# A change to a kernel

A Trainium2 kernel in raw Bass. Each change is traced through the code before it is run; then its result is given, and at the end why.

## The inputs

From the reference program:

~~~python
kernel_name = 'mk_seq_postln_d1_jaxref_r8_d602ba'
_drawn_inputs = setup_inputs
def setup_inputs(seed: int=0):
    np.random.seed(seed)
    _w = jnp.asarray
    def _L0_attn_setup():
        import jax, jax.numpy as jnp
        import numpy as np
        DIM = 128
        N_HEADS = 16
        B, T = (2, 256)
        key = jax.random.key(seed)
        ks = jax.random.split(key, 9)
        s = 1.0 / np.sqrt(DIM)
        return {'x': jax.random.normal(ks[0], (B, T, DIM), dtype=jnp.float32), 'Wq': jax.random.normal(ks[1], (DIM, DIM), dtype=jnp.float32) * s, 'bq': jnp.zeros((DIM,), dtype=jnp.float32), 'Wk': jax.random.normal(ks[2], (DIM, DIM), dtype=jnp.float32) * s, 'bk': jnp.zeros((DIM,), dtype=jnp.float32), 'Wv': jax.random.normal(ks[3], (DIM, DIM), dtype=jnp.float32) * s, 'bv': jnp.zeros((DIM,), dtype=jnp.float32), 'Wo': jax.random.normal(ks[4], (DIM, DIM), dtype=jnp.float32) * s, 'bo': jnp.zeros((DIM,), dtype=jnp.float32)}
    _L0_attn_in = _L0_attn_setup()
    def _L0_ffn_setup():
        import jax, jax.numpy as jnp
        import numpy as np
        B, S, D, E, F = (2, 128, 128, 14, 256)
        key = jax.random.key(seed)
        k0, k1, k2, k3 = jax.random.split(key, 4)
        h = jax.random.normal(k0, (B, S, D), jnp.float32)
        gate_w = jax.random.normal(k1, (E, D), jnp.float32) * 0.02
        w1 = jax.random.normal(k2, (E, D, F), jnp.float32) * (1.0 / np.sqrt(D).astype(np.float32))
        b1 = jnp.zeros((E, F), jnp.float32)
        w2 = jax.random.normal(k3, (E, F, D), jnp.float32) * (1.0 / np.sqrt(F).astype(np.float32))
        b2 = jnp.zeros((E, D), jnp.float32)
        return {'h': h, 'gate_w': gate_w, 'w1': w1, 'b1': b1, 'w2': w2, 'b2': b2}
    _L0_ffn_in = _L0_ffn_setup()
    _d = {'L0_attn_x': _L0_attn_in['x'], 'L0_attn_Wq': _L0_attn_in['Wq'], 'L0_attn_bq': _L0_attn_in['bq'], 'L0_attn_Wk': _L0_attn_in['Wk'], 'L0_attn_bk': _L0_attn_in['bk'], 'L0_attn_Wv': _L0_attn_in['Wv'], 'L0_attn_bv': _L0_attn_in['bv'], 'L0_attn_Wo': _L0_attn_in['Wo'], 'L0_attn_bo': _L0_attn_in['bo'], 'L0_ffn_gate_w': _L0_ffn_in['gate_w'], 'L0_ffn_w1': _L0_ffn_in['w1'], 'L0_ffn_b1': _L0_ffn_in['b1'], 'L0_ffn_w2': _L0_ffn_in['w2'], 'L0_ffn_b2': _L0_ffn_in['b2']}
    _x0 = _d['L0_attn_x']
    _d['L0_attn_x'] = jax.random.normal(jax.random.fold_in(jax.random.key(seed), 1), (8, 512, 128), dtype=_x0.dtype)
    del _x0
    return _d
def setup_inputs(seed=0):
    import zlib
    import numpy as np
    out = dict(_drawn_inputs(seed))
    spreads = {'L0_attn_bq': (0.0, 0.63),
     'L0_attn_bk': (0.0, 0.8),
     'L0_attn_bv': (0.0, 0.1),
     'L0_attn_bo': (0.0, 0.1),
     'L0_ffn_b1': (0.0, 0.348),
     'L0_ffn_b2': (0.0, 0.1)}
    factors = {}
    for name, (base, spread) in spreads.items():
        noise = np.random.default_rng([zlib.crc32(name.encode()), seed]).standard_normal(out[name].shape)
        drawn = base * np.exp(spread * noise) if base else spread * noise
        out[name] = jnp.asarray(drawn.astype(out[name].dtype))
    for name, factor in factors.items():
        out[name] = (out[name] * factor).astype(out[name].dtype)
    return out
~~~

## The kernel

This version passes the check below. Parts that the changes do not touch are left out, as marked.

~~~python
from contextlib import ExitStack
import concourse.bass as bass
from concourse import mybir
ALU = mybir.AluOpType
ACT = mybir.ActivationFunctionType
AX = mybir.AxisListType
F32 = mybir.dt.float32
# ... lines 8 to 13 stand in the diff
    H = 16
    HD = D // H
    NQ = T // P
    NG = H // 4
    E, _, F = w1.shape
    FC = F // P
    NTOK = B * T
    TILES = NTOK // P
    TOPK = 2
# ... lines 23 to 36 left out
    FULL = 32
# ... lines 38 to 40 left out
    SCALE = 1.0 / float(D) ** 0.5
    EPS = 1e-5
    NEG = -1e30
    NBANK = 10
    NUNIT = 5
    EB = NQ * E
    with ExitStack() as ctx:
        def sb(name, shape, dt=F32):
            return ctx.enter_context(nc.sbuf_tensor(name, shape, dt))
# ... lines 50 to 62 left out
        DG = D + E
# ... lines 64 to 72 left out
        PER = NQ * TOPK * D
        side = sb("side", [P, 3 * PER])
        part = {n: side[:, T // 2 * at:T // 2 * (at + 1)].bitcast(BF16)
# ... lines 76 to 89 left out
        onT_sb = sb("onT_sb", [P, T])
        xb = sb("xb", [P, NQ, DG])
        xbo = sb("xbo", [P, NQ, DG])
# ... lines 93 to 111 stand in the diff
        rank = sb("rank", [P, NQ, E])
        nxt = sb("nxt", [P, E])
        reg0 = sb("reg0", [P, E])
# ... lines 115 to 117 left out
        lgm = sb("lgm", [P, TILES * E])
        dm = sb("dm", [P, TILES])
# ... lines 120 to 141 left out
        PICK = 8
# ... lines 143 to 150 left out
        def fin_o(q):
            home = vst[:].rearrange("p i h w -> p (i h w)") if q < 3 else \
                side[:] if q < KNOWN else experts[:].rearrange("p e f -> p (e f)")
            at = (q % 3) * PER
# ... lines 155 to 170 left out
        S = {n: sem(n) for n in """
            wk_loaded wq_loaded bk_loaded bq_loaded weights_loaded experts_loaded bias_placed tab_T
            picks_ready picked stacked_act stacked_dve
            idents_ready masks_ready iota_ready const_ready scratch_src scratch_set
            st_zeroed xT_loaded xTv_loaded x_loaded xbo_ready
            q_parts k_parts q_left k_left q_stored k_stored m_split m_turned
# ... lines 177 to 186 left out
        ITEMS = ("ot", "q", "k", "va", "vb", "on", "woa", "wob", "rk")
        filled = {n: sem(n + "_filled") for n in ITEMS if n not in ("ot", "on")}
        drained = {n: sem(n + "_drained") for n in ITEMS if n not in ("q", "k")}
# ... lines 190 to 193 left out
        out_stored = sem("out_stored")
        qk_loaded = [sem(f"qk_loaded_{c}") for c in range(NG)]
# ... lines 196 to 202 stand in the diff
        TWO = 2 * STRIP
        UNIT_PARTS = ([(7, 0)], [(6, 0), (0, 7 * TWO)], [(5, 0), (1, 6 * TWO)], [(4, 0), (2, 5 * TWO)], [(3, 0)])
# ... lines 205 to 207 left out
        PV_EXPS = {0: 7, 1: 9, 3: 9, 2: 10}
        OT_AT = (0, 8, -1)
# ... lines 210 to 237 stand in the diff
            return LINKS_POOL * min(b, KNOWN) + 2 * max(b - KNOWN, 0)
        def closing(b):
# ... lines 240 to 247 stand in the diff
            if item == "m":
                bb, cc = ahead(b, c, 1)
                return bb, cc, bb * NG + cc
            bb = b + {"q": 1, "k": 2, "va": 0, "vb": 0}.get(item, -1)
# ... lines 252 to 258 stand in the diff
                if n < 0:
                    n, bb = len(ORDER) - 1, bb - 1
                item = MISC[ORDER[n]]
                ob, _, count = owner(bb, ORDER[n][0], item)
                if live(ob):
                    return item, count + 1
# ... lines 265 to 268 left out
        def multiply(eng, c):
            first = HD * (c - 1)
            eng.tensor_tensor(o_sb[:, :, first:first + 2 * HD].rearrange("p n (two d) -> p n two d", two=2),
                              ov[:].rearrange("p n (two w) -> p n two w", two=2)[:, :, :, 0:HD],
                              rz[:].unsqueeze(3).to_broadcast([P, TB, 2, HD]), ALU.mult).then_inc(S["o_ready"], 1)
        def lookup(engine, row, top, j):
            at = j if j < FULL else j - FULL
# ... lines 276 to 284 left out
        def y_bank(j):
            return psum[:, 4 + (j % 2 if j < FULL else j % 4), 0:D]
        def lags(engine, j):
            return (1, 2) if j < TAIL_STEPS[engine] else (HLAG, YLAG)
        def late(engine, j, n):
            first = j - lags(engine, j)[n]
            return first if j < TAIL_STEPS[engine] or first >= TAIL_STEPS[engine] - (1, 2)[n] else -1
        TAIL = {
            "pe": {(0, 5): (0, 1), (0, 7): (2,), (0, 9): (3,), (1, 0): (4, 5), (1, 4): (6,),
                   (1, 6): (7, 8, 9, 10, 11)},
            "act": {(0, 5): (0, 1, 2, 3), (1, 0): (4, 5), (1, 4): (6, 7, 8), (2, 4): (9, 10), (3, 2): (11,)},
            "dve": {(0, 9): (4,), (1, 1): (5, 6), (1, 5): (7,), (1, 9): (8,), (2, 5): (9,), (2, 9): (10,),
                    (3, 3): (11,), (3, 7): (12,)}}
        DVE_AHEAD = 4
        SPREADS = ((0, 1), (2, 3), (4, 5))
        TAIL_STEPS = {"pe": 12, "act": 12, "dve": 13}
        TABLE_STEP = 13
        TAKE_STEP = 16
        OUT_AHEAD = 4
        OUT_FIRST = 9
# ... lines 305 to 310 stand in the diff
            h = g % 2
            at = {0: h * T, 1: 2 * T + h * T, 3: 2 * T + h * T + 3 * P, 2: 4 * T + h * 2 * P}[j]
            return at, T - P * j
        def pad_rows(eng, engine, first, end):
            eng.wait_ge(S["free_known"], 1)
            _, rows = nc.values_load_multi_w_load_instructions(
                first_free[0:1, first:end], engines=(engine,), min_val=0, max_val=DUMP,
                skip_runtime_bounds_check_because="a region holds every token and a tile more")
            for row in rows:
                eng.dma_start(xs_dram[bass.ds(row, P), :], pad[:]).then_inc(S["padded"], 16)
        block = ctx.enter_context(nc.Block())
        @block.sync
        def _(sp):
# ... lines 324 to 330 left out
            def load_weights():
                sp.dma_start(xTv_sb[:], xT[0]).then_inc(S["xTv_loaded"], 16)
                sp.dma_start(wv_sb[:, 0:D], WvT).then_inc(S["weights_loaded"], 16)
            def load_wo():
# ... lines 335 to 338 left out
                sp.dma_start(bo_bc[:, 0:D], bo.to_broadcast([P, D])).then_inc(S["wo_loaded"], 16)
# ... lines 340 to 487 left out
        def _(pool):
# ... lines 489 to 493 left out
            pool.affine_select(out=nident[:], in_=nident[:], compare_op=ALU.not_equal, fill=-1.0, base=0,
                               pattern=[[-1, P]], channel_multiplier=1).then_inc(S["masks_ready"], 1)
            done_picks = 2
            for n, rows in enumerate(PICKS):
                for r in rows:
                    pool.wait_ge(S["picks_ready"], done_picks)
                    pool.affine_select(out=picks[:, n, :], in_=picks[:, n, :], compare_op=ALU.not_equal, fill=1.0,
                                       base=-PICK - r, pattern=[[1, PICK + 2 * P]], channel_multiplier=-8
                                       ).then_inc(S["picks_ready"], 1)
                    done_picks += 1
            for row in (6, 7, 64 + 6, 64 + 7):
                pool.wait_ge(S["picks_ready"], done_picks)
                pool.affine_select(out=k_ones[:], in_=k_ones[:], compare_op=ALU.not_equal, fill=1.0, base=-row,
                                   pattern=[[1, 1]], channel_multiplier=1).then_inc(S["picks_ready"], 1)
# ... lines 508 to 512 left out
            pool.affine_select(out=ident[:], in_=ident[:], compare_op=ALU.not_equal, fill=1.0, base=0,
                               pattern=[[-1, P]], channel_multiplier=1).then_inc(S["idents_ready"], 1)
            pool.wait_ge(S["masks_ready"], 5)
            pool.affine_select(out=bmask[:], in_=bmask[:], compare_op=ALU.is_ge, fill=NEG, base=0,
                               pattern=[[0, 2], [-1, P]], channel_multiplier=1).then_inc(S["masks_ready"], 1)
            pool.affine_select(out=bident[:], in_=bident[:], compare_op=ALU.not_equal, fill=1.0, base=0,
# ... lines 519 to 525 stand in the diff
            pool.iota(slot[:], [[1, TOPK], [TOPK, NQ]], base=0, channel_multiplier=TOPK * NQ,
                      allow_small_or_imprecise_dtypes=True).then_inc(S["iota_ready"], 1)
            pool.iota(tile_no[:], [[0, 1]], base=0, channel_multiplier=1,
                      allow_small_or_imprecise_dtypes=True).then_inc(S["iota_ready"], 1)
            pool.memset(pad[:, 0:D], 0.0).then_inc(S["iota_ready"], 1)
            pool.iota(pad[:, D:ROW].bitcast(I32), [[0, ROW - D]], base=TOPK * NTOK,
                      channel_multiplier=1).then_inc(S["iota_ready"], 1)
            pool.iota(reg0[:], [[REG, E]], base=0, channel_multiplier=0,
                      allow_small_or_imprecise_dtypes=True).then_inc(S["iota_ready"], 1)
            pool.memset(mhalf[:], -0.5).then_inc(S["iota_ready"], 1)
            def reciprocal_spread(b):
                pool.wait_ge(S["aggr_ready"], NQ * (b + 1))
# ... lines 538 to 547 stand in the diff
                pool.tensor_tensor(placed[:], hot[:], rank[:].unsqueeze(1).to_broadcast([P, TOPK, NQ, E]), ALU.mult
                                   ).then_inc(link, 1)
                pool.wait_ge(link, n + 1)
                pool.tensor_tensor(placed[:, :, :, 0:7], placed[:, :, :, 0:7], placed[:, :, :, 7:E], ALU.add
                                   ).then_inc(link, 1)
                pool.wait_ge(link, n + 2)
                pool.tensor_tensor(placed[:, :, :, 0:3], placed[:, :, :, 0:3], placed[:, :, :, 3:6], ALU.add
                                   ).then_inc(link, 1)
                pool.wait_ge(link, n + 3)
                pool.tensor_tensor(placed[:, :, :, 0:1], placed[:, :, :, 0:1], placed[:, :, :, 1:2], ALU.add
                                   ).then_inc(link, 1)
                pool.tensor_tensor(placed[:, :, :, 2:3], placed[:, :, :, 2:3], placed[:, :, :, 6:7], ALU.add
                                   ).then_inc(link, 1)
                pool.wait_ge(link, n + 5)
                pool.tensor_tensor(posf[:].unsqueeze(3), placed[:, :, :, 0:1], placed[:, :, :, 2:3], ALU.add
                                   ).then_inc(link, 1)
                pool.wait_ge(link, n + LINKS_POOL)
                if not (b < 2):
                    pool.wait_ge(scattered[odd], (b - odd) * (NQ * TOPK * 8))
# ... lines 567 to 574 stand in the diff
                            if p == 1 and c == 0 and live(b - 1):
                                scale_output(b - 1, 3)
                            if p == 1 and c == 2 and not closing(b):
                                scale_output(b, 1)
                            if c == 1 and p == 1 and live(b - 1):
# ... lines 580 to 590 left out
                            if closing(b) and (c, p) == (2, 0):
                                place_ids(b - 1, 1 - odd)
                            if closing(b) and (c, p) in LAST["early"]:
                                send(b - 1, 1 - odd, LAST["early"][c, p])
                            if c == 0 and p == 0 and live(b - 1):
                                add_bias(b - 1)
                    if c == 0 and b == B:
# ... lines 598 to 604 stand in the diff
                        put_out(OUT_AHEAD, OUT_FIRST)
                    if c == 3 and b == B:
                        send(b - 1, 1 - odd, range(TOPK * NQ))
            def scale_output(b, c):
                pairs = (b * NG + c) // 2
                pool.wait_ge(S["rz_ready"], pairs + 1)
                if c == 1 and b > 0:
                    pool.wait_ge(drained["on"], b)
                multiply(pool, c)
            def add_bias(b):
                pool.wait_ge(S["x_loaded"], 16 * (b + 1))
                if not (b == 0):
                    pool.wait_ge(drained["wob"], b)
                else:
                    pool.wait_ge(S["bo_folded"], 1)
                pool.wait_ge(drained["vb"], b + 1)
                pool.tensor_tensor(xbo[:], xb[:], bo_bc[:].unsqueeze(1).to_broadcast([P, NQ, DG]),
                                   ALU.add).then_inc(S["xbo_ready"], 1)
            def place_ids(b, odd):
# ... lines 624 to 627 left out
                for k in range(TOPK):
                    pool.tensor_copy(x1s[odd][k][:, :, D:D + 1].bitcast(I32), slot[:, k, :].unsqueeze(2)
                                     ).then_inc(S["x1_ids"], 1)
                pool.wait_ge(S["x1_ids"], TOPK * (b + 1))
                pool.tensor_scalar(slot[:], slot[:], float(T * TOPK), None, ALU.add).then_inc(S["slot_ready"], 1)
            def send_rows(b, c, p, odd):
# ... lines 634 to 639 stand in the diff
                    pool.wait_ge(S["x1_ids"], TOPK * (b + 1))
                    pool.wait_ge(S["x1b_ready"], b + 1)
                for n in these:
                    k, i = n // NQ, n % NQ
                    pool.indirect_dma_start(
                        xs_dram, bass.IndirectOffsetOnAxis(pos[:, odd, k, i:i + 1], 0), x1s[odd][k][:, i, :], None,
                        bounds_check=DUMP - 1).then_inc(scattered[odd], 16)
# ... lines 647 to 655 left out
            def spread(n):
                these = SPREADS[n]
                at, count = these[0], len(these)
                pool.wait_ge(S["fin_moments"], 2 * NQ * (these[-1] + 1))
                rs, off, mv_of = (t[:, at:at + count] for t in (fin_rs, fin_off, fin_mv))
                pool.tensor_scalar(rs, mv_of[:, :, :, 1], EPS, None, ALU.add).then_inc(S["fin_terms"], 1)
                pool.tensor_scalar(off, mv_of[:, :, :, 0], -1.0, None, ALU.mult).then_inc(S["fin_terms"], 1)
# ... lines 663 to 666 left out
                pool.tensor_tensor(off, off, rs, ALU.mult).then_inc(S["fin_off"], 1)
# ... lines 668 to 670 left out
        def _(act):
            def exp_bank(b, c, k):
# ... lines 673 to 679 left out
                act.activation(probs[:, c % 2, p, kk * T:(kk + 1) * T], ps_t[:, k % 2, :], ACT.Exp,
                               scale=SCALE).then_inc(S["exp_done"], 1)
# ... lines 682 to 692 left out
            def keep_values(b, item):
                first = 0 if item == "va" else 2
                halves = ps_m[:, 0:2 * DG].rearrange("p (i w) -> p i w", i=2)
                act.wait_ge(filled[item], b + 1)
# ... lines 697 to 700 left out
                if item == "va" and not (b == 0):
                    act.wait_ge(S["xbo_ready"], b)
                act.activation(xb[:, first:first + 2, D:DG], halves[:, :, D:DG], ACT.Copy
                               ).then_inc(drained[item], 1)
            def layernorm_rows(b, rows, odd):
                if not (b < 2):
                    act.wait_ge(scattered[odd], (b - odd) * (NQ * TOPK * 8))
                    act.wait_ge(S["xr_copied"], 16 * (b - 1))
# ... lines 709 to 715 stand in the diff
                        item = MISC.get((c, k - 1) if k else (c - 1, NBANK - 1))
                        if item in ("va", "vb") and live(owner(b, c, item)[0]):
                            keep_values(owner(b, c, item)[0], item)
                        for name in ("q", "k"):
                            for n in (1, 2, 3):
                                if MISC.get((c, k - 1 - PART_STEP * (n - 1))) == name:
                                    ob = owner(b, c, name)[0]
                                    if live(ob) and not (ob == 0):
# ... lines 724 to 729 left out
                        if (c, k) == (LAST["copy"] if closing(b) else (3, 1)) and live(b - 1):
                            act.wait_ge(S["x1_ready"], NQ * b)
# ... lines 732 to 754 left out
            def step(j):
# ... lines 756 to 761 left out
                if tile_live(j):
# ... lines 763 to 765 left out
                    for ch in range(FC):
                        last = act.activation(hT_sb[:, j % RING, P * ch:P * ch + P], psum[:, 2 + j % 2, P * ch:P * ch + P],
# ... lines 768 to 774 stand in the diff
                q, k, i = n // (TOPK * NQ), n // NQ % TOPK, n % NQ
                act.activation(diag[:, q, k, i, :], ident[:], ACT.Copy,
                               scale=gw[:, 4 + k, q * NQ + i:q * NQ + i + 1]).then_inc(S["diag_ready"], 1)
# ... lines 778 to 784 left out
            def scale_rows(q, rows):
                for n in rows:
                    at = xr[:, q * T + P * n:q * T + P * n + P]
                    act.activation(at, at, ACT.Identity, bias=fin_off[:, q, n:n + 1], scale=fin_rs[:, q, n:n + 1]
                                   ).then_inc(S["fin_ready"], 1)
            for q in range(B - LEFT):
                act.wait_ge(S["fin_off"], 1 + [q in these for these in SPREADS].index(True))
# ... lines 792 to 798 left out
        def _(pe):
# ... lines 800 to 808 left out
            def score_unit(b, c, u):
# ... lines 810 to 820 left out
                for x in range(2):
# ... lines 822 to 829 left out
                    t, at = UNIT_PARTS[u][-1]
# ... lines 831 to 842 left out
            def score_bank(b, c, k):
# ... lines 844 to 849 left out
                for g in (2 * pair, 2 * pair + 1):
                    for j in range(NQ):
                        at, w = seg(g, j)
# ... lines 853 to 860 left out
            def pv(b, c, tiles):
# ... lines 862 to 870 left out
                for j in tiles:
                    for g in range(4):
                        at, w = seg(g, j)
# ... lines 874 to 893 left out
            def shared(b, c, k, item, odd):
                ob, oc, n = owner(b, c, item)
                if not live(ob) or (item in ("q", "k") and ob == 0):
                    return
                prev = before(b, c, k)
                if prev is not None and prev[0] in ("q", "k"):
                    pe.wait_ge(S[prev[0] + "_parts"], 3 * prev[1])
                elif prev is not None:
                    pe.wait_ge(drained[prev[0]], prev[1])
                if item in ("q", "k"):
                    if item == "k" and b == 0:
                        pe.wait_ge(S["bo_folded"], 1)
                    project(ob, item, ps_m)
                    return
                halves = ps_m[:, 0:2 * DG].rearrange("p (i w) -> p i w", i=2)
                if item in ("va", "vb"):
                    if ob == 0 and item == "va":
                        pe.wait_ge(S["weights_loaded"], 16)
                    pe.wait_ge(S["xTv_loaded"], 16 * (ob + 1))
                    for n in range(2):
                        i = n if item == "va" else n + 2
                        last = columns(halves[:, n, :], xTv_sb[:, P * i:P * i + P], wv_sb[:], start=True, stop=True)
                if item in ("woa", "wob"):
                    if closing(ob) and item == "woa":
                        pe.wait_ge(S["tables_ready"], 1)
                    pe.wait_ge(drained["on"], ob + 1)
                    for n in range(2):
                        i = n if item == "woa" else n + 2
                        last = columns(halves[:, n, :], onT_sb[:, P * i:P * i + P], wo_sb[:], start=True, stop=True)
                if item == "rk":
                    if ob == 0:
                        pe.wait_ge(S["const_ready"], 4)
                    pe.wait_ge(S["hot_ready"], ob + 1)
                    columns(ps_m[:, 0:EB], tri[:], hotb[:].rearrange("p i e -> p (i e)"), start=True, stop=False)
                    for i in range(NQ):
                        behind = NQ - i
                        last = columns(ps_m[:, E * (i + 1):EB + E].rearrange("p (n e) -> p n e", e=E), ones[:],
                                       hotb[:, i:i + 1, :].to_broadcast([P, behind, E]), start=False,
                                       stop=(i == NQ - 1))
                last.then_inc(filled[item], 1)
            def body(b, odd):
                for c in range(NG):
# ... lines 936 to 941 left out
                    waiting = (b, c) == (-1, 3)
                    if waiting:
                        shared(b, c, 2, "k", odd)
                    for k in range(NBANK):
# ... lines 946 to 950 left out
                        if k in pv_at and live(pb_):
# ... lines 952 to 954 left out
                        if b == B:
                            for j in TAIL["pe"].get((c, k), ()):
# ... lines 957 to 964 stand in the diff
                                    ob = owner(b, c, name)[0]
                                    if live(ob) and not (ob == 0):
                                        take_off(ob, name, n, ps_m)
            def turn_table(n):
                if n == 0:
                    pe.wait_ge(drained["rk"], B - 1)
                    pe.wait_ge(S["first_link"], FIRST_STEPS)
                else:
                    pe.wait_ge(drained["rk"], B)
# ... lines 974 to 979 left out
            def fold(part):
                if part == 0:
                    pe.wait_ge(drained["vb"], 1)
                    pe.wait_ge(S["wo_loaded"], 16 * 9)
                    pe.transpose(ps_m[:, 0:P], wo_sb[:, 0:D], ident[:])
                    pe.transpose(ps_m[:, P:2 * P], bo_bc[:, 0:D], ident[:]).then_inc(S["w_turned"], 1)
# ... lines 986 to 1092 left out
        def _(dve):
            def linker(s, base):
                n = [0]
                def link(ins):
# ... lines 1097 to 1157 left out
            def normalise(b, c, by_dve):
# ... lines 1159 to 1162 left out
                dve.transpose(ov[:].rearrange("p n w -> p (n w)"), ps_o).then_inc(drained["ot"], 1)
                dve.wait_ge(drained["ot"], pairs + 1)
                halves = ov[:].rearrange("p n (two w) -> p n two w", two=2)
                dve.reciprocal(rz[:].unsqueeze(3), halves[:, :, :, HD:HD + 1]).then_inc(S["rz_ready"], 1)
# ... lines 1167 to 1169 left out
            def turn_rows(b):
                if not (b == 0):
                    dve.wait_ge(filled["wob"], b)
                dve.wait_ge(S["o_ready"], NG // 2 * (b + 1))
                dve.transpose(onT_sb[:], o_sb[:].rearrange("p n w -> p (n w)")).then_inc(drained["on"], 1)
            def split_maxima(b, c):
# ... lines 1176 to 1179 left out
                dve.tensor_tensor(low, nmax[:, c, :], high, ALU.subtract).then_inc(S["m_split"], 1)
# ... lines 1181 to 1184 left out
            def last_ids():
# ... lines 1186 to 1188 left out
                for k in range(TOPK):
                    dve.tensor_copy(x1s[odd][k][:, :, D:D + 1].bitcast(I32), slot[:, k, :].unsqueeze(2)
                                    ).then_inc(S["x1_ids"], 1)
            def last_variance():
                dve.wait_ge(S["aggr_ready"], NQ * B)
# ... lines 1194 to 1200 stand in the diff
                dve.wait_ge(drained["wob"], B - 1)
                dve.wait_ge(drained["vb"], B)
                dve.tensor_tensor(xbo[:], xb[:], bo_bc[:].unsqueeze(1).to_broadcast([P, NQ, DG]),
                                  ALU.add).then_inc(S["xbo_ready"], 1)
            def statistics(b, rows):
                dve.wait_ge(drained["woa" if rows[0] == 0 else "wob"], b + 1)
                for i in rows:
                    dve.bn_stats(st[:, i, :], y[:, i, 0:D]).then_inc(S["stats_ready"], 1)
            def aggregates(b):
                for i in range(NQ):
                    dve.wait_ge(S["stats_ready"], NQ * b + i + 1)
                    dve.bn_aggr(mv[:, i, :], st[:, i, :]).then_inc(S["aggr_ready"], 1)
            def shared(b, c, item, odd):
                ob, oc, n = owner(b, c, item)
                if not live(ob):
                    return
                done = drained[item]
                if item in ("woa", "wob"):
                    first = 0 if item == "woa" else 2
                    halves = ps_m[:, 0:2 * DG].rearrange("p (i w) -> p i w", i=2)
# ... lines 1221 to 1226 stand in the diff
                    dve.wait_ge(filled["rk"], ob + 1)
                    dve.wait_ge(S["top_link"], NTOP * (ob + 1))
                    dve.tensor_tensor(rank[:], ps_m[:, 0:EB].rearrange("p (i e) -> p i e", i=NQ),
                                      nxt[:].unsqueeze(1).to_broadcast([P, NQ, E]), ALU.add
                                      ).then_inc(S["rank_link"], 1)
                    dve.wait_ge(S["rank_link"], ob + 1)
                    dve.tensor_tensor(nxt[:], nxt[:], ps_m[:, EB:EB + E], ALU.add).then_inc(done, 1)
# ... lines 1234 to 1284 stand in the diff
                rows_of, tiles_of = tabs[:, 0, :], tabs[:, 1, :]
                table(dve.tensor_scalar(rows_of, rows_of, 1.0 / P, last_part - 0.5 + 1.0 / 512, ALU.mult, ALU.add))
# ... lines 1287 to 1297 left out
            def first_table(part):
                tiles_of, upto, step_to = (tabs[:, n, :] for n in range(1, 4))
                if part == 0:
                    dve.wait_ge(S["iota_ready"], 8)
                    dve.wait_ge(drained["rk"], KNOWN)
# ... lines 1303 to 1385 left out
            def rank_part(b, part, odd):
                link, n = S["place_link"], placed_by(b)
                if part == 0:
                    dve.wait_ge(S["pos_ready"], b)
                    dve.wait_ge(drained["rk"], b + 1)
                    dve.tensor_tensor(placed[:], hot[:], rank[:].unsqueeze(1).to_broadcast([P, TOPK, NQ, E]), ALU.mult
                                      ).then_inc(link, 1)
                if part == 1:
                    dve.wait_ge(link, n + 1)
                    dve.tensor_reduce(posf[:], placed[:], AX.X, ALU.add).then_inc(link, 1)
                if part == 2:
                    dve.wait_ge(link, n + 2)
                    if not (b < 2):
                        dve.wait_ge(scattered[odd], (b - odd) * (NQ * TOPK * 8))
                    dve.tensor_copy(pos[:, odd, :, :], posf[:]).then_inc(S["pos_ready"], 1)
            def body(b, odd):
                for c in range(NG):
# ... lines 1403 to 1406 left out
                    for k in range(NBANK):
# ... lines 1408 to 1412 left out
                        if k == ot_at and live(ahead(b, c, back)[0]) and c % 2 == parity:
                            normalise(*ahead(b, c, back), b == B or closing(b) and c > 0)
                            if b == B:
                                turn_rows(b - 1)
                        if (c, k) == ON_AT and live(b) and live(b - 1):
# ... lines 1418 to 1426 stand in the diff
                            aggregates(b - 1)
                        if (c, k) == AGGR_AT and b == B:
                            last_variance()
                        if (c, k) == OFFSET_AT and b == B:
# ... lines 1431 to 1441 stand in the diff
                        if b == B:
                            for j in TAIL["dve"].get((c, k), ()):
# ... lines 1444 to 1451 stand in the diff
                        if closing(b) and (c, k) == TABLE_AT[3]:
                            take_table(0)
# ... lines 1454 to 1462 stand in the diff
                if j == TAKE_STEP:
                    take_table(1)
# ... lines 1465 to 1468 left out
            for q in range(B + 1):
# ... lines 1470 to 1483 left out
                if q < B:
                    dve.wait_ge(S["clipped"], q + 1)
                    dve.tensor_tensor(rows, rows, fin[:, q % FIN, :], ALU.add).then_inc(S["residual_dve"], 1)
            dve.wait_ge(S["fin_moments"], 2 * NQ * B)
            two = slice(B - LEFT, B)
            dve.tensor_scalar(fin_var[:], fin_mv[:, two, :, 1], 0.25, EPS / 4, ALU.mult, ALU.add).then_inc(S["fin_last"], 1)
            dve.wait_ge(S["fin_rooted"], 1)
            link = linker(S["fin_last"], 1)
# ... lines 1492 to 1529 left out
~~~

## The check

Each version is built for the chip and then run in the instruction-level simulator with its race detector on. The run must end, and the outputs must be finite and agree with the reference within bounds. A version can fail by a data race, a semaphore race, a deadlock, NaN or inf, wrong values, a read of memory that it has not written, or a refusal by the build. The simulator fills memory that was never written with NaN and refuses most reads of bytes that still belong to an earlier tile.

## Change 1, to the kernel above

~~~diff
--- before.py
+++ after.py
@@ -8,6 +8,7 @@
 F32R = mybir.dt.float32r
 BF16 = mybir.dt.bfloat16
 I32 = mybir.dt.int32
+U32 = mybir.dt.uint32
 def post_ln_attention_moe(nc, x, xT, WqT, bq, WkT, bk, WvT, bv, WoT, bo, gateT, w1, b1T, w2, b2, out):
     B, T, D = x.shape
     P = 128
@@ -93,19 +94,17 @@
         y = sb("y", [P, NQ, DG])
         st = sb("st", [P, NQ, 6])
         mv = sb("mv", [P, NQ, 2])
-        rstd = sb("rstd", [P, NQ])
+        rstd = sb("rstd", [P, TILES])
         vpe = sb("vpe", [P, NQ])
         mhalf = sb("mhalf", [P, NQ])
         moff = sb("moff", [P, NQ])
         x1s = [[sb(f"x1_{parity}_{choice}", [P, NQ, ROW]) for choice in ("first", "second")]
                for parity in ("even", "odd")]
         xr = sb("xr", [P, TILES * D])
-        rev = sb("rev", [P, NQ, E])
-        lg2 = sb("lg2", [P, NQ, E])
-        tmp = sb("tmp", [P, NQ, E])
-        tm1 = sb("tm1", [P, NQ, E])
-        top_v = sb("top_v", [P, TOPK, TILES])
-        top_i = sb("top_i", [P, TOPK, NQ])
+        column = sb("column", [P, NQ, E])
+        best = sb("best", [P, TILES, 8])
+        best_at = sb("best_at", [P, NQ, 8], U32)
+        top_v = sb("top_v", [P, TILES, TOPK])
         hot = sb("hot", [P, TOPK, NQ, E])
         placed = sb("placed", [P, TOPK, NQ, E])
         hotb = sb("hotb", [P, NQ, E], BF16)
@@ -196,7 +195,7 @@
         MISC = {
             (0, 2): "q", (0, 9): "va",
             (1, 1): "vb", (1, 3): "woa", (1, 5): "wob",
-            (3, 2): "k", (3, 9): "rk"}
+            (2, 4): "rk", (3, 2): "k"}
         PART_STEP = 2
         UNIT_AT = {1: 0, 3: 1, 5: 2, 7: 3, 9: 4}
         STRIP = 32
@@ -210,28 +209,26 @@
         ON_AT = (1, 1)
         OT_LAST = (1, 0, -2)
         FOLD_AT = {0: 0, 3: 1, 6: 2}
-        SHARED_AT = {(1, 4): "woa", (1, 6): "wob", (3, 9): "rk"}
+        SHARED_AT = {(1, 4): "woa", (1, 6): "wob", (2, 5): "rk"}
         STATS_AT = {(1, 5): (0, 1), (1, 7): (2, 3)}
         AGGR_AT = (1, 8)
         LOGITS_AT = (2, 2)
+        RANK_AT = (2, 6)
         LN_AT = {(2, 6): (0, 1), (2, 8): (2, 3)}
-        TOP_AT = {(2, 4): (0,), (2, 6): (1,), (2, 8): (2,), (3, 1): (3,), (3, 2): (4,), (3, 4): (5,), (3, 6): (6,)}
-        NTOP = 11
+        TOP_AT = {(1, 8): (0,), (2, 0): (1,), (2, 1): (2,), (2, 2): (3,), (2, 6): (4,)}
+        NTOP = 2 * NQ + 1
         LINKS_POOL = 6
         LAST = {
-            "misc": {**{at: item for at, item in MISC.items() if item != "rk"}, (2, 8): "rk"},
-            "shared": {**{at: item for at, item in SHARED_AT.items() if item != "rk"}, (2, 9): "rk"},
-            "top": {(2, 2): (0, 1, 2, 3, 4, 5), (2, 6): (6,)},
-            "rank": {(2, 9): (0, 1, 2)},
             "ln": {(2, 4): (0, 1), (2, 6): (2, 3)},
             "copy": (2, 8),
-            "scatter": {(0, 1): (0, 1), (1, 0): (2, 3, 4), (1, 1): (5, 6, 7)},
+            "scatter": {(0, 0): (2,), (0, 1): (3, 4), (1, 0): (5, 6), (1, 1): (7,)},
             "early": {(2, 1): range(TOPK * NQ)}}
-        TABLE_AT = ((2, 6), (3, 0), (3, 7), (3, 8))
+        TABLE_AT = ((2, 0), (3, 0), (3, 7), (3, 8))
         BIAS_AT = (0, 3)
         IDS_AT = (0, 4)
         OFFSET_AT = (2, 1)
-        SCATTER_AT = {(0, 1): (0, 1), (1, 0): (2,), (1, 1): (3,), (2, 0): (4, 5), (2, 1): (6, 7)}
+        SCATTER_NEXT = {(3, 1): (0, 1)}
+        SCATTER_AT = {(0, 0): (2,), (0, 1): (3,), (1, 0): (4,), (1, 1): (5,), (2, 0): (6,), (2, 1): (7,)}
         def live(b):
             return 0 <= b < B
         def placed_by(b):
@@ -240,8 +237,6 @@
             return b == B - 1
         def last_group(b, c):
             return closing(b) and c == NG - 1
-        def misc_of(b):
-            return LAST["misc"] if closing(b) else MISC
         def ahead(b, c, n):
             return b + (c + n) // NG, (c + n) % NG
         def owner(b, c, item):
@@ -252,7 +247,7 @@
             return bb, None, bb
         ORDER = sorted(MISC)
         def before(b, c, k):
-            n = ORDER.index((3, 9) if misc_of(b)[c, k] == "rk" else (c, k))
+            n = ORDER.index((c, k))
             bb = b
             for _ in range(3 * len(ORDER)):
                 n -= 1
@@ -305,6 +300,10 @@
         FIRST_STEPS = 17
         TAB_STEPS = 13
         DIAG_FROM = 14
+        def lg_of(b):
+            return lgm[:, b * EB:(b + 1) * EB].rearrange("p (i e) -> p i e", i=NQ)
+        def rstd_of(b):
+            return rstd[:, b * NQ:(b + 1) * NQ]
         def tile_live(j, count=NT):
             return 0 <= j < count
         def seg(g, j):
@@ -519,7 +518,7 @@
                                pattern=[[-1, P]], channel_multiplier=1).then_inc(S["masks_ready"], 1)
             pool.affine_select(out=tri[:], in_=tri[:], compare_op=ALU.is_gt, fill=0.0, base=0,
                                pattern=[[1, P]], channel_multiplier=-1).then_inc(S["masks_ready"], 1)
-            pool.iota(rev[:], [[0, NQ], [-1, E]], base=E, channel_multiplier=0,
+            pool.iota(column[:], [[0, NQ], [1, E]], base=0, channel_multiplier=0,
                       allow_small_or_imprecise_dtypes=True).then_inc(S["iota_ready"], 1)
             pool.iota(nxt[:], [[REG, E]], base=0, channel_multiplier=0,
                       allow_small_or_imprecise_dtypes=True).then_inc(S["iota_ready"], 1)
@@ -538,10 +537,12 @@
                 pool.tensor_scalar(vpe[:], mv[:, :, 1], EPS, None, ALU.add).then_inc(S["vpe_ready"], 1)
                 pool.tensor_scalar(moff[:], mv[:, :, 0], -1.0, None, ALU.mult).then_inc(S["moff_link"], 1)
                 pool.wait_ge(S["vpe_ready"], b + 1)
-                pool.tensor_tensor(rstd[:], vpe[:], mhalf[:], ALU.pow).then_inc(S["rstd_ready"], 1)
+                pool.tensor_tensor(rstd_of(b), vpe[:], mhalf[:], ALU.pow).then_inc(S["rstd_ready"], 1)
                 pool.wait_ge(S["rstd_ready"], b + 1)
                 pool.wait_ge(S["moff_link"], b + 1)
-                pool.tensor_tensor(moff[:], moff[:], rstd[:], ALU.mult).then_inc(S["moff_ready"], 1)
+                pool.tensor_tensor(moff[:], moff[:], rstd_of(b), ALU.mult).then_inc(S["moff_ready"], 1)
+                pool.tensor_tensor(lg_of(b), y[:, :, D:DG], rstd_of(b).unsqueeze(2).to_broadcast([P, NQ, E]), ALU.mult
+                                   ).then_inc(S["lg_link"], 1)
             def positions(b, odd):
                 pool.wait_ge(drained["rk"], b + 1)
                 link, n = S["place_link"], placed_by(b)
@@ -567,8 +568,8 @@
                 pool.tensor_copy(pos[:, odd, :, :], posf[:]).then_inc(S["pos_ready"], 1)
             def body(b, odd):
                 for c in range(NG):
-                    if c == 0 and live(b) and live(b - 2):
-                        positions(b - 2, odd)
+                    if c == 3 and live(b) and live(b - 1) and not closing(b):
+                        positions(b - 1, 1 - odd)
                     if live(b):
                         n = (b * NG + c) * NBANK
                         for p in range(2):
@@ -598,7 +599,7 @@
                         put_out(0, OUT_AHEAD)
                     if c == 1 and not live(b) and live(b - 1):
                         pool.wait_ge(S["vpe_ready"], b)
-                        pool.tensor_tensor(rstd[:], vpe[:], mhalf[:], ALU.pow).then_inc(S["rstd_ready"], 1)
+                        pool.tensor_tensor(rstd_of(b - 1), vpe[:], mhalf[:], ALU.pow).then_inc(S["rstd_ready"], 1)
                     if c == 2 and live(b) and live(b - 1) and not closing(b):
                         place_ids(b - 1, 1 - odd)
                     if c == 2 and b == B:
@@ -634,6 +635,8 @@
                 at = LAST["scatter"] if closing(b) else SCATTER_AT
                 if (c, p) in at and live(b - 2):
                     send(b - 2, odd, at[c, p])
+                if (c, p) in SCATTER_NEXT and live(b - 1) and not closing(b):
+                    send(b - 1, 1 - odd, SCATTER_NEXT[c, p])
             def send(b, odd, these):
                 if 0 in these:
                     pool.wait_ge(S["pos_ready"], b + 1)
@@ -709,7 +712,7 @@
                 act.wait_ge(S["moff_ready"], b + 1)
                 for i in rows:
                     act.activation(x1s[odd][0][:, i, 0:D], y[:, i, 0:D], ACT.Identity, bias=moff[:, i:i + 1],
-                                   scale=rstd[:, i:i + 1]).then_inc(S["x1_ready"], 1)
+                                   scale=rstd_of(b)[:, i:i + 1]).then_inc(S["x1_ready"], 1)
             def body(b, odd):
                 for c in range(NG):
                     for k in range(NBANK):
@@ -768,7 +771,7 @@
                                               ACT.Gelu, bias=expert(j)[:, B1_AT + ch:B1_AT + ch + 1])
                     last.then_inc(S["gelu_done"], 1)
             batches(body)
-            act.wait_ge(S["top_link"], NTOP * B + 2)
+            act.wait_ge(S["top_link"], NTOP * B + 3)
             act.activation(lgm[:], lgm[:], ACT.Exp).then_inc(S["gate_exp"], 1)
             act.activation(dm[:], dm[:], ACT.Exp).then_inc(S["gate_exp"], 1)
             def diagonal(n):
@@ -957,8 +960,8 @@
                                 step(j)
                         if closing(b) and (c, k) == TABLE_AT[2]:
                             turn_table(0)
-                        if (c, k) in misc_of(b) and not (waiting and misc_of(b)[c, k] == "k"):
-                            shared(b, c, k, misc_of(b)[c, k], odd)
+                        if (c, k) in MISC and not (waiting and MISC[c, k] == "k"):
+                            shared(b, c, k, MISC[c, k], odd)
                         for name in ("q", "k"):
                             for n in (1, 2):
                                 if MISC.get((c, k - PART_STEP * n)) == name:
@@ -1194,7 +1197,7 @@
                 dve.tensor_scalar(vpe[:], mv[:, :, 1], EPS, None, ALU.add).then_inc(S["vpe_ready"], 1)
             def last_offset():
                 dve.wait_ge(S["rstd_ready"], B)
-                dve.scalar_tensor_tensor(out=moff[:], in0=mv[:, :, 0], scalar=-1.0, in1=rstd[:], op0=ALU.mult,
+                dve.scalar_tensor_tensor(out=moff[:], in0=mv[:, :, 0], scalar=-1.0, in1=rstd_of(B - 1), op0=ALU.mult,
                                          op1=ALU.mult).then_inc(S["moff_ready"], 1)
             def last_bias():
                 dve.wait_ge(S["x_loaded"], 16 * B)
@@ -1221,6 +1224,8 @@
                     dve.wait_ge(filled[item], ob + 1)
                     if item == "woa":
                         dve.wait_ge(S["xbo_ready"], ob + 1)
+                        if not (ob == 0):
+                            dve.wait_ge(S["lg_link"], ob)
                     dve.tensor_tensor(y[:, first:first + 2, :], halves, xbo[:, first:first + 2, :], ALU.add
                                       ).then_inc(done, 1)
                 if item == "rk":
@@ -1234,51 +1239,41 @@
             def logits(b):
                 dve.wait_ge(drained["wob"], b + 1)
                 dve.wait_ge(S["rstd_ready"], b + 1)
-                dve.tensor_tensor(lg_of(b), y[:, :, D:DG], bc(rstd[:]), ALU.mult).then_inc(S["lg_link"], 1)
-            def lg_of(b):
-                return lgm[:, bass.ds(b * EB, EB)].rearrange("p (i e) -> p i e", i=NQ)
-            def top_of(b, k):
-                return top_v[:, k, bass.ds(b * NQ, NQ)]
+                dve.tensor_tensor(lg_of(b), y[:, :, D:DG], bc(rstd_of(b)), ALU.mult).then_inc(S["lg_link"], 1)
             def bc(a):
                 return a.unsqueeze(2).to_broadcast([P, NQ, E])
             def top_wait(b, n):
                 dve.wait_ge(S["top_link"], NTOP * b + n)
             def top_part(b, part):
                 link = S["top_link"]
-                if part in (0, 3):
-                    k, cur, n = (0, lg_of(b), 0) if part == 0 else (1, lg2[:], 6)
-                    if part == 0:
-                        dve.wait_ge(S["lg_link"], b + 1)
-                    else:
-                        top_wait(b, n)
-                    dve.tensor_reduce(top_of(b, k), cur, AX.X, ALU.max).then_inc(link, 1)
-                    top_wait(b, n + 1)
-                    dve.tensor_tensor(tmp[:], cur, bc(top_of(b, k)), ALU.is_equal).then_inc(link, 1)
-                if part in (1, 4):
-                    k, n = (0, 2) if part == 1 else (1, 8)
-                    top_wait(b, n)
-                    dve.tensor_tensor(tm1[:], tmp[:], rev[:], ALU.mult).then_inc(link, 1)
-                    top_wait(b, n + 1)
-                    dve.tensor_reduce(top_i[:, k, :], tm1[:], AX.X, ALU.max).then_inc(link, 1)
+                if part == 0:
+                    dve.wait_ge(drained["woa"], b + 1)
+                    dve.wait_ge(drained["wob"], b + 1)
+                    for i in range(NQ):
+                        dve.max(best[:, b * NQ + i, :], y[:, i, D:DG]).then_inc(link, 1)
+                if part == 1:
+                    for i in range(NQ):
+                        top_wait(b, i + 1)
+                        dve.max_index(best_at[:, i, :], best[:, b * NQ + i, :], y[:, i, D:DG]).then_inc(link, 1)
                 if part == 2:
-                    top_wait(b, 4)
+                    top_wait(b, 2 * NQ)
                     if not (b == 0):
                         dve.wait_ge(S["place_link"], placed_by(b - 1) + 1)
-                    dve.tensor_tensor(hot[:, 0], rev[:], bc(top_i[:, 0, :]), ALU.is_equal).then_inc(link, 1)
-                    top_wait(b, 5)
-                    dve.scalar_tensor_tensor(out=lg2[:], in0=hot[:, 0], scalar=-3e38, in1=lg_of(b), op0=ALU.mult,
-                                             op1=ALU.add).then_inc(link, 1)
-                if part == 5:
-                    top_wait(b, 10)
-                    dve.tensor_tensor(hot[:, 1], rev[:], bc(top_i[:, 1, :]), ALU.is_equal).then_inc(link, 1)
-                    top_wait(b, 11)
+                    dve.tensor_tensor(hot[:], column[:].unsqueeze(1).to_broadcast([P, TOPK, NQ, E]),
+                                      best_at[:, :, 0:TOPK].rearrange("p i k -> p k i").unsqueeze(3).to_broadcast(
+                                          [P, TOPK, NQ, E]), ALU.is_equal).then_inc(link, 1)
+                if part == 3:
+                    top_wait(b, NTOP)
                     dve.tensor_tensor(hotb[:], hot[:, 0], hot[:, 1], ALU.add).then_inc(S["hot_ready"], 1)
-                if part == 6 and b == B - 1:
-                    top_wait(b, 11)
+                if part == 4 and b == B - 1:
+                    dve.wait_ge(S["lg_link"], B)
+                    dve.tensor_tensor(top_v[:], best[:, :, 0:TOPK], rstd[:].unsqueeze(2).to_broadcast([P, TILES, TOPK]),
+                                      ALU.mult).then_inc(link, 1)
+                    top_wait(b, NTOP + 1)
                     every = lgm[:].rearrange("p (t e) -> p t e", e=E)
-                    dve.tensor_tensor(every, every, top_v[:, 0, :].unsqueeze(2).to_broadcast([P, TILES, E]),
+                    dve.tensor_tensor(every, every, top_v[:, :, 0:1].to_broadcast([P, TILES, E]),
                                       ALU.subtract).then_inc(link, 1)
-                    dve.tensor_tensor(dm[:], top_v[:, 1, :], top_v[:, 0, :], ALU.subtract).then_inc(link, 1)
+                    dve.tensor_tensor(dm[:], top_v[:, :, 1], top_v[:, :, 0], ALU.subtract).then_inc(link, 1)
             def counts():
                 return dve.tensor_tensor(tabs[:, 0, :], nxt[:], reg0[:], ALU.subtract)
             def tiles(table, last_part):
@@ -1418,9 +1413,8 @@
                             turn_rows(b - 1)
                         if (b, c) == (0, 2) and k - 1 in FOLD_AT:
                             fold(FOLD_AT[k - 1])
-                        shared_at = LAST["shared"] if closing(b) else SHARED_AT
-                        if (c, k) in shared_at:
-                            shared(b, c, shared_at[c, k], odd)
+                        if (c, k) in SHARED_AT:
+                            shared(b, c, SHARED_AT[c, k], odd)
                         if (c, k) in STATS_AT and live(b - 1):
                             statistics(b - 1, STATS_AT[c, k])
                         if (c, k) == AGGR_AT and live(b - 1):
@@ -1431,11 +1425,10 @@
                             last_offset()
                         if (c, k) == IDS_AT and b == B:
                             last_ids()
-                        if (c, k) == LOGITS_AT and live(b - 1):
+                        if (c, k) == LOGITS_AT and b == B:
                             logits(b - 1)
-                        top_at = LAST["top"] if closing(b) else TOP_AT
-                        if (c, k) in top_at and live(b - 1):
-                            for part in top_at[c, k]:
+                        if (c, k) in TOP_AT and live(b - 1):
+                            for part in TOP_AT[c, k]:
                                 top_part(b - 1, part)
                         if b == B and (c, k) == BIAS_AT:
                             last_bias()
@@ -1444,8 +1437,8 @@
                                 step(j)
                         if closing(b) and (c, k) == TABLE_AT[0]:
                             first_table(0)
-                        if closing(b) and (c, k) in LAST["rank"]:
-                            for n in LAST["rank"][c, k]:
+                        if (c, k) == RANK_AT and live(b - 1) and b >= B - 1:
+                            for n in range(3):
                                 rank_part(b - 1, n, 1 - odd)
                         if closing(b) and (c, k) == TABLE_AT[1]:
                             first_table(1)
@@ -1454,9 +1447,6 @@
                             for j in range(DVE_AHEAD):
                                 step(j)
                             first_table(2)
-                        if (c, k) == (3, 9) and b == B:
-                            for n in range(3):
-                                rank_part(b - 1, n, 1 - odd)
             batches(body)
             second_table()
             for j in range(TAIL_STEPS["dve"], NT + WR):
~~~

### Trace

1. Hunks in order.
- `U32` is added.
- `rstd` grows to [P,32]. `rev`, `lg2`, `tmp`, `tm1` and `top_i` go. `column`, `best` and `best_at` (U32) come. `top_v` becomes [P,32,2].
- `MISC`: `rk` moves (3,9)→(2,4). `SHARED_AT`: `rk` at (2,5). `RANK_AT` is (2,6). New `TOP_AT`, `NTOP` 11→9, trimmed `LAST`, `TABLE_AT[0]` at (2,0), new scatter tables.
- `misc_of` is removed and `before` simplified. `lg_of` moves up and `rstd_of` comes.
- Pool: `column` iota; the gate logits product, incrementing `lg_link`; `positions(b - 1)` at c==3; `SCATTER_NEXT`.
- ACT: per-batch `rstd` scale, final wait `NTOP * B + 3`.
- PE: `MISC` used directly.
- DVE: `lg_link` wait before `woa`, new `top_part`, `logits` only at b==B, `rank_part` at (2,6).

2. Sizes: B=8, NQ=4, TILES=32, E=14, EB=56. Words removed: 4·56+64+8=296. Words added: 56+256+32+64+28=436. Growth is 560 bytes per partition.

3. Top-2 counts. Part 0 issues four `dve.max`, part 1 four `dve.max_index`, part 2 one `hot` write, so 9 = `2 * NQ + 1`. For batch b the base is 9b. `max_index` i waits 9b+i+1, `hot` waits 9b+8, `hotb` waits 9b+9. At b=7 part 4 adds one (73), waits `NTOP + 1` → 63+10=73, then adds two to reach 75. ACT waits 9·8+3=75. Every count agrees.

4. Operands of the new instructions. `y[:, i, D:DG]` is 14 fp32 values in SBUF and the maximum output is 8 wide. `best_at` holds U32 indices. The `hot` compare has in1 `[1,2],[8,4],[0,14]`, three free dimensions. The Trainium skill describes `s3s3d3_tt` as three 3-D patterns and says the engine converts integer operands to fp32, exact below 2^24; indices 0..13 are exact. `hot` comes out in (k, i, e) order, as `rearrange("p i k -> p k i")` gives.

5. Are the values the same? Choosing on raw `y` instead of `y*rstd` keeps order, as `rstd` = (var+EPS)^-0.5 is positive. `top_v` is `best*rstd`, `lgm` is `y*rstd`, so the subtraction is consistent. `column` counts 0..13 against an index, replacing the reversed count. The values hold.

6. Is `y` written before Pool reads its gate columns? `reciprocal_spread` waits `aggr_ready` NQ*(b+1). The aggregates wait `stats_ready`, whose instructions wait `drained` of `woa` and `wob`, so all four rows are finished. Is the next overwrite held? `dve.wait_ge(S["lg_link"], ob)`: for ob=1 it needs 1, batch 0's Pool product; for ob=7 it needs 7, batches 0..6. The `wob` write follows that wait on the same queue. For DVE's own reads, `hot` waited for all `max_index` completions, which read `y`, before the next batch. Closed by the `lg_link` wait.

7. `lg_link` has two producers. Pool gives batches 0..6 provided `reciprocal_spread(b-1)` is called while b is live; its call lies in lines left out, but its context is under `live(b)`. DVE gives batch 7 in `logits` at b==B. DVE passed `lg_link`≥7 in `woa(7)` before its own increment, so that increment cannot stand in for a Pool one. `wait_ge(S["lg_link"], B)` then needs all eight. Pool's eighth `rstd_of(7)` is signalled by `rstd_ready` 8, awaited by `logits`. Thus reading all of `rstd` into `top_v` is ordered: each Pool product follows its `rstd_ready` wait.

8. `hot` and `rank` reuse. Part 2 of batch b waits `placed_by(b - 1) + 1`. `closing` has `LINKS_POOL * min(b, KNOWN)`; Pool runs `positions(b-1)` for b=1..6, batches 0..5, which fits KNOWN=6. Batch 6 waits 30+1=31, the first Pool link of batch 5, issued in body 6 at c==3. Batch 7 waits 36+1=37, DVE's `rank_part(6)`. That first link reads both `hot` and `rank`, so the later `rank` write at (2,5), on the same queue after the (2,1) wait, is covered as well. The earlier `hotb` read of `hot` is closed because DVE waited `filled["rk"]`, and PE raised that after `hot_ready`.

9. `ps_m` order with `rk` at (2,4). `ORDER` is q(0,2), va(0,9), vb(1,1), woa(1,3), wob(1,5), rk(2,4), k(3,2). `rk` waits `drained["wob"]`, `k` waits `drained["rk"]`, and q now falls back to `k_parts`. In body 0 `rk` is not live, so `k` falls back to vb and also waits `bo_folded`. `hotb` is rewritten at (2,2) after `filled["rk"]` of the previous batch. `rank` is written before the draining increment, and `rank_link` is awaited before `nxt` is updated. Closed.

10. Does the table see the wrong counts? `first_table(0)` waits `drained["rk"]` 6 and now stands at (2,0) of body 7; `nxt` gains batch 6 only at (2,5). Keeping (2,6) would have mixed batches, and the move avoids it. Part 1's lines are left out. `turn_table(0)` waits `drained["rk"]` 7, which comes at (2,5) of body 7, before (3,7).

11. Scatter. Ordinary batch: `SCATTER_NEXT` sends 0,1 in body b+1; `SCATTER_AT` sends 2..7 one at a time in body b+2. Batch 5: 0,1 in body 6, then `LAST["scatter"]` covers 2,(3,4),(5,6),7 in body 7. Batch 6 goes through `early`, batch 7 at the end. Eight each, 128 per batch. `positions(5)` waits `scattered[1]` 4·64=256, batches 1 and 3; batch 3 was completed in body 5. `positions(4)` in body 5 likewise needs batches 0 and 2, sent by body 4. `pos` uses parity 1-odd, while the sends in flight use odd. `0 in these` is still true of the first send, so `pos_ready`, `x1_ids` and `x1b_ready` are awaited there; `place_ids` precedes at c==2. Whether the call to `send_rows` reaches c==3 is in left-out lines.

12. Deadlock? Pool at c==3 waits `drained["rk"]`, DVE (2,5), which waits PE (2,4), which waits `hot_ready`, DVE (2,2), which waits Pool's `positions` of the body before. No loop. Pool (3,1) waits ACT's copy at (3,1), whose printed wait is ACT's own `x1_ready`. In body 7, Pool's (2,1) send waits `rank_part(6)` at DVE (2,6), earlier than the old (2,9). In body 8, DVE (1,8) gives `vpe_ready`, Pool the power, DVE (2,1) and (2,2) proceed, PE (2,4) follows; PE's tail steps all lie by (1,6), so DVE's step 9 at (2,5) lacks none of them.

13. `rank_part(6)` takes over `placed` and `posf` from Pool: `pos_ready` 6 is Pool's last write of batch 5, after its whole chain. `rank` is ready through `drained["rk"]` 7. Part 2 waits `scattered[0]` 6·64=384, batches 0, 2 and 4. The DVE then runs batch 7 at b=8 after `pos_ready` 7. Closed.

14. `column` is first read at (2,1) of body 1, against (2,4) for `rev`. It keeps the same place in Pool's `iota_ready` sequence; no DVE wait for `iota_ready` comes before that read, as with `nxt`, but the `xbo_ready` wait before `woa` does, and Pool raises `xbo_ready` on a later instruction than the iotas. No verdict rests on it. Users of the removed names in hidden lines cannot be seen either.

15. Weighing: no printed line shows a fault. The riskiest new access is Pool's read of `y` on a cross-engine path, closed by `dve.wait_ge(S["lg_link"], ob)`; next is the early `hot`/`rank` overwrite, closed by `placed_by(b - 1) + 1`. What remains is the U32 operand. The forecast is a pass.

Verdict before the run: it passes the check (chance of passing: 80 in 100).

### Result

The version deadlocked.

~~~text
DeadlockException: Deadlock detected!
simulate(): machine quiescent with 13 timeline(s) still parked — deadlock:
  Core 0: DVE waits for PE, PE waits for DVE.
  Core 0: DVE is stuck at I-13936 (EventSemaphore, just before kernel.py:1234): rk_filled (Sem199) is 7 and must be >= 8. PE I-11789 (Matmult, kernel.py:805) would add 1, but comes 38 instructions after I-11742, where PE is stuck.
  Core 0: PE is stuck at I-11742 (Matmult, kernel.py:1034): y_copied (Sem182) is 5 and must be >= 6. DVE I-13941 (TensorTensor, kernel.py:1357) would add 1, but comes 3 instructions after I-13936, where DVE is stuck; 71 more instructions would add to it.
  Core 0: PL is stuck at I-2314 (RegisterMove, just before kernel.py:654): y_copied (Sem182) is 5 and must be >= 6. DVE I-13941 (TensorTensor, kernel.py:1357) would add 1, but comes 3 instructions after I-13936, where DVE is stuck; 71 more instructions would add to it.
  Core 0: SP is stuck at I-709 (DMACopy, kernel.py:442): x1_ready (Sem159) is 28 and must be >= 32. ACT I-3677 (Activation, kernel.py:714) would add 1, but comes 6 instructions after I-3668, where ACT is stuck; 3 more instructions would add to it.
  Core 0: ACT is stuck at I-3668 (EventSemaphore, just before kernel.py:763): xsT_filled (Sem176) is 10 and must be >= 11. PE I-11746 (Matmult, kernel.py:1011) would add 1, but comes 3 instructions after I-11742, where PE is stuck; 66 more instructions would add to it.
~~~

## Trying a fix

DVE waits for `rk_filled` 8 in body 8 at (2,5), ahead of its tail step 9, whose add takes `y_copied` from 5 to 6. PE waits for that 6 in its steps at (1,6), and rk's matmul is 38 instructions further on, at (2,4). Two y banks mean that tile 7 needs six copies; with lag 2 that is likely PE step 9. Change 1 moved rk from (3,9), after DVE steps 9 to 12, to (2,4) and (2,5), but kept PE steps 7 to 11 at (1,6). Pool, ACT and SP are held up behind this cycle. A repair must issue rk before the PE steps that need DVE step 9 or later. Moving PE steps 9, 10 and 11 to (2,5) does so, and rk keeps its early place.

~~~diff
--- before.py
+++ after.py
@@ -287,5 +287,5 @@
         TAIL = {
             "pe": {(0, 5): (0, 1), (0, 7): (2,), (0, 9): (3,), (1, 0): (4, 5), (1, 4): (6,),
-                   (1, 6): (7, 8, 9, 10, 11)},
+                   (1, 6): (7, 8), (2, 5): (9, 10, 11)},
             "act": {(0, 5): (0, 1, 2, 3), (1, 0): (4, 5), (1, 4): (6, 7, 8), (2, 4): (9, 10), (3, 2): (11,)},
             "dve": {(0, 9): (4,), (1, 1): (5, 6), (1, 5): (7,), (1, 9): (8,), (2, 5): (9,), (2, 9): (10,),
~~~

PE steps 7 and 8 need at most five copies, which DVE has made by (1,9). The rk matmul then follows `hot_ready` from (2,2), DVE passes (2,5), and its steps 9, 10 and 11 release the moved PE steps in turn. ACT reaches its steps 9 and 10 without holding anything that rk needs. The order of the steps and their counts stay. The risk is a hidden dependence inside a step, or a later fault that the deadlock hid. Chance of passing: 82 in 100.

The patched version passed the check.

The pass confirms that PE's early tail steps closed the cycle; it was not run on a chip. The patch cures the fault and gives up only the slot of PE steps 9 to 11 ahead of rk. "A repair must issue rk before the PE steps" is too strong: DVE steps 9 to 11 placed before (2,5) would supply the same copies. Which tile a step handles was inferred from `lags`, `y_bank` and the counts in the message, because the body of PE's `step` is left out, and no run tested each moved step alone.

## Why change 1 failed

Each queue issues in order, so a wait also holds back everything behind it. The code and the message give that rule, and the waits here are mutual. Before the change DVE met rk at (3, 9), after its steps 9 to 12, and so released PE first. A chip would hang too: the Trainium skill's page on debugging hangs lists unsatisfiable semaphore waits as a cause.

The trace in hindsight. Step 12 went wrong: "PE's tail steps all lie by (1,6), so DVE's step 9 at (2,5) lacks none of them." It tested only what DVE needs from PE. It assumed that PE could finish steps 7 to 11 without later DVE steps, and so wrote "PE (2,4) follows". Step 15's "no printed line shows a fault" is too strong, since `TAIL`, `SHARED_AT` and `y_bank` are printed and show the risk, although PE's wait on `y_copied` stands in left-out lines.

The warning was the pair of banks in `y_bank` for j < FULL: tile j's product needs tile j - 2 copied out. In DVE's body the `SHARED_AT` call stands above the `TAIL` loop, so in the shared slot (2, 5) the rk wait comes before step 9. The patched version leaves both at that slot and takes the dependent PE steps out of rk's way.

Step 8 also credits the `LINKS_POOL * min(b, KNOWN)` line to `closing`; it is the return of `placed_by`. The count there is unaffected. Step 14 gives (2,4) for the first read of `rev`, but only part 1 of the old `top_part` reads it first, and the old `TOP_AT` puts part 1 at (2,6). The deadlock does not depend on this.

To carry over. When a producer and its consumer move to an earlier slot in a hand-placed schedule, list everything each in-order queue issues before the new slot, and check waits in both directions, including bank-reuse waits in interleaved tail work.
